# A change to a kernel

A Trainium2 kernel in raw Bass. Each change is traced through the code before it is run; then its result is given, and at the end why.

## The inputs

From the reference program:

~~~python
kernel_name = 'mk_recurrent_d1_jaxref_r8_1e2448'
~~~

The reference program's inputs, by name, type and shape:

~~~text
L0_attn_hidden_states: float32 [2, 512, 512]
L0_attn_in_proj_w: float32 [18560, 512]
L0_attn_conv_w: float32 [10240, 1, 4]
L0_attn_conv_b: float32 [10240]
L0_attn_dt_bias: float32 [128]
L0_attn_D: float32 [128]
L0_attn_norm_w: float32 [8192]
L0_attn_out_proj_w: float32 [512, 8192]
L0_ffn_w1: int32 [5504, 64]
L0_ffn_s1: float32 [11008]
L0_ffn_w2: int32 [5504, 64]
L0_ffn_s2: float32 [11008]
L0_ffn_w3: int32 [5504, 64]
L0_ffn_s3: float32 [11008]
~~~

## The kernel

This version passes the check below. Parts that the changes do not touch are left out, as marked.

~~~python
from contextlib import ExitStack
import concourse.bass as bass
from concourse import mybir
ALU = mybir.AluOpType
ACT = mybir.ActivationFunctionType
F32 = mybir.dt.float32
R32 = mybir.dt.float32r
I32 = mybir.dt.int32
BF16 = mybir.dt.bfloat16
P = 128
SEQS, SEQ, DIM = 2, 512, 512
KT = DIM // P
HEADS, HD = 128, 64
GROUPS, CHUNK = 8, 128
INTER = HEADS * HD
GCH = INTER // GROUPS
HALF = GCH // 2
HH = HALF // HD
NC = SEQ // CHUNK
TT = SEQS * SEQ // P
CONVS = GCH // P + 2
STEPS = 2 * NC
BODIES = SEQS * GROUPS
JOBS = CONVS + 2
NQ = 6
Q_DT, Q_DEC, Q_DR, Q_ECS, Q_CS, Q_CD = range(NQ)
EPS = 1e-5
DT_MIN, DT_MAX = 0.001, 100.0
HIDDEN = 1376
MT = HIDDEN // P
MREST = HIDDEN - MT * P
X_POS = [0, 2, 4, 5, 6, 7, 8, 9]
B_POS, C_POS = 1, 3
X_JOB = [0, 2, 4, 5, 7, 9, 10, 11]
B_JOB, C_JOB, G_JOB, BT_JOB = 1, 3, 6, 8
class Body:
    def __init__(self, n, seq, group):
        self.n, self.seq, self.group = n, seq, group
    def plus(self, d):
        if isinstance(self.n, int):
            return Body(self.n + d, (self.n + d) // GROUPS, (self.n + d) % GROUPS)
        return Body(self.n + d, self.seq, self.group + d)
    def exists(self):
        return not isinstance(self.n, int) or 0 <= self.n < BODIES
    def is_number(self, n):
        return isinstance(self.n, int) and self.n == n
def at(body, s, d):
    s += d
    return body.plus(s // STEPS), s % STEPS
def wait(eng, sem, count):
    if isinstance(count, int) and count <= 0:
        return
    eng.wait_ge(sem, count)
FILL, DRAIN = Body(-1, 0, 0), Body(BODIES, 0, 0)
# ... lines 55 to 67 left out
def build(nc, x, w_conv, w_gate, w_out, w_dt, conv_p, norm_p, head_p, consts, w1q, w1s, w3q, w3s,
# ... lines 69 to 71 left out
    cs_d = nc.dram_tensor("cs_d", (TT, HEADS, CHUNK), F32).ap()
    hp_d = nc.dram_tensor("hp_d", (SEQS, 2 * GROUPS, P, NQ, NC, HH), F32).ap()
    mamba_d = nc.dram_tensor("mamba_d", (TT, P, DIM), F32).ap()
    with ExitStack() as ctx:
        def sem(name):
            return ctx.enter_context(nc.semaphore(name))
        def alloc(stack, name, shape, dt=F32):
            return stack.enter_context(nc.sbuf_tensor(name, [P] + shape, dt))
# ... lines 80 to 83 left out
        main = ExitStack()
# ... lines 85 to 89 left out
        sig = alloc(main, "sig", [SEQ])
        b_t = alloc(main, "b_t", [SEQ])
        c_t = alloc(main, "c_t", [SEQ])
        cw_all = alloc(main, "cw_all", [GROUPS, CONVS, 5])
        nw_all = alloc(main, "nw_all", [GROUPS, 8])
        cw = alloc(main, "cw", [CONVS, 5])
        nw = alloc(main, "nw", [8])
        gate_hi = [alloc(main, f"gate_hi{h}", [KT, HALF], R32) for h in range(2)]
        gate_lo = [alloc(main, f"gate_lo{h}", [KT, HALF], R32) for h in range(2)]
        raw_o = alloc(main, "raw_o", [DIM])
        xt = alloc(main, "xt", [8, SEQ])
        gm = alloc(main, "gm", [NC, CHUNK])
        b_tok = alloc(main, "b_tok", [NC, P])
        gate2 = alloc(main, "gate2", [2, HALF])
        lm = alloc(main, "lm", [HH, CHUNK])
        cs_row = alloc(main, "cs_row", [HH, CHUNK])
        hp = [alloc(main, f"hp{h}", [NQ, NC, HH]) for h in range(2)]
        xdt = alloc(main, "xdt", [2, HALF])
        rstd_in = alloc(main, "rstd_in", [2, NC])
        rstd = alloc(main, "rstd", [NC])
        neg_half = alloc(main, "neg_half", [8])
        four_eps = alloc(main, "four_eps", [1])
        pre = ExitStack()
        x_in = alloc(pre, "x_in", [TT, DIM])
        stage = alloc(pre, "stage", [2 * GROUPS, NQ, NC, HH])
        wdt_raw = alloc(pre, "wdt_raw", [KT, P])
        wdt_hi = alloc(pre, "wdt_hi", [KT, P], R32)
        qt = [alloc(pre, f"qt{q}", [TT, CHUNK]) for q in range(NQ)]
        wdt_lo = alloc(pre, "wdt_lo", [KT, P], R32)
        heads = alloc(pre, "heads", [3])
        bn = alloc(pre, "bn", [TT, 6])
        mv = alloc(pre, "mv", [TT, 2])
        ln_r = alloc(pre, "ln_r", [TT])
        ones = alloc(pre, "ones", [CHUNK])
        pre.close()
        wout_hi, wout_lo = [], []
        for h in range(2):
# ... lines 127 to 155 left out
        bank = [ctx.enter_context(nc.psum_tensor(f"bank{i}", [P, 512], F32)) for i in range(8)]
        ps_a, ps_g, ps_t, ps_yoff, ps_ydiag, ps_s, ps_o = bank[0:2], *bank[2:8]
# ... lines 158 to 176 left out
        init_p = sem("init_p")
# ... lines 178 to 185 left out
        a_done = sem("a_done")
        a_free = sem("a_free")
        cw_half = sem("cw_half")
        cw_done, nw_done = sem("cw_done"), sem("nw_done")
        tap0 = sem("tap0")
        taps = sem("taps")
        th_done = sem("th_done")
        sig_done = sem("sig_done")
        conv_done = sem("conv_done")
        chi_done = sem("chi_done")
        clo_done = sem("clo_done")
        gm_done = sem("gm_done")
        tx_done = sem("tx_done")
# ... lines 199 to 212 left out
        rv_done = sem("rv_done")
# ... lines 214 to 221 left out
        gate_done = sem("gate_done")
        tg_done = sem("tg_done")
        g2_done = sem("g2_done")
# ... lines 225 to 246 left out
        N_CHAIN_ACT = 3 * SEQS + 1 + TT
        def store_out(sp, t):
            sp.wait_ge(r2_done, t + 1)
            sp.dma_start(out_t[t], fh[:, t % 2, :]).then_inc(o_out[t % 2], 16)
        @block.sync
        def _(sp):
# ... lines 253 to 258 left out
            sp.dma_start(mask[:, :], consts[1]).then_inc(small_in, 16)
            sp.dma_start(cw_all[:, :, :, :], conv_p).then_inc(small_in, 16)
            sp.dma_start(nw_all[:, :, :], norm_p).then_inc(small_in, 16)
            def load_conv(body, pos):
                wait(sp, wlo_c, CONVS * body.n + pos - 1)
                sp.dma_start(raw_c[:, pos % 2, :], w_conv[body.group, pos]).then_inc(rawc_in[pos % 2], 16)
            def load_gate(body, pos):
                wait(sp, wlo_g, 8 * body.n + pos)
                sp.dma_start(raw_g[:, :], w_gate[body.group, pos]).then_inc(rawg_in, 16)
            def load_out(body, pos):
                wait(sp, wlo_o, 8 * body.n + pos)
                sp.dma_start(raw_o[:, :], w_out[body.group, pos]).then_inc(rawo_in, 16)
            def load_hp(body, h):
                wait(sp, t_done, STEPS * (body.n - 1) + NC * h + NC)
                wait(sp, xd_done, STEPS * (body.n - 1) + NC * h + NC)
                sp.dma_start(hp[h][:, :, :, :], hp_d[body.seq, 2 * body.group + h]).then_inc(hp_in[h], 16)
            def load_row(body, s):
                wait(sp, seg_done, HH * (STEPS * body.n + s))
                sp.dma_start(cs_row[:, :, :],
                             cs_d[NC * body.seq + s % NC,
                                  bass.ds(2 * HH * body.group + HH * (s // NC), HH), :].partition_broadcast(P)
                             ).then_inc(row_in, 16)
# ... lines 281 to 315 left out
            def load_up(m, m_rows):
                for i, (wq, ws) in enumerate(((w1q, w1s), (w3q, w3s))):
                    wait(sp, flo_done[i], m)
                    v = [t[:, :].rearrange("p (k j) -> p k j", k=KT)[:, :, 0:m_rows] for t in (q_raw[i], q_s[i])]
                    sp.dma_start(v[0], wq[:, :, bass.ds(m * P, m_rows)]).then_inc(q_in[i], 16)
                    sp.dma_start(v[1], ws[:, :, bass.ds(m * P, m_rows)]).then_inc(q_in[i], 16)
            def load_down(m, m_rows):
                wait(sp, flo_done[2], m)
                sp.dma_start(q_raw[2][0:m_rows, :], w2q[bass.ds(m * P, m_rows), :]).then_inc(q_in[2], 16)
                sp.dma_start(q_s[2][0:m_rows, :], w2s[bass.ds(m * P, m_rows), :]).then_inc(q_in[2], 16)
            def ahead(s):
                if s == 2:
                    sp.wait_ge(a_done, JOBS * (BODIES - 1) + X_JOB[7] + 1)
                    load_up(0, P)
                    load_down(0, P)
                    sp.dma_start(shl[:, :], shifts[0]).then_inc(sh_in, 16)
                    sp.dma_start(shr[:, :], shifts[1]).then_inc(sh_in, 16)
                if s == 5:
                    load_up(1, P)
# ... lines 335 to 337 left out
            def load_q(m, k, rows):
                load_up(m, rows)
                load_down(m - 1, P)
# ... lines 341 to 356 left out
        def _(pe):
            def project(body, pos, job, w):
                pe.wait_ge(wlo_c, CONVS * body.n + pos + 1)
                wait(pe, a_free, JOBS * body.n + job - 1)
                t = slice(body.seq * SEQ, (body.seq + 1) * SEQ)
                split_mm(pe, ps_a[job % 2][:, :], [
                    (conv_hi[w][:, k, :], conv_lo[w][:, k, :], xn_hi[:, k, t], xn_lo[:, k, t])
                    for k in range(KT)]).then_inc(a_done, 1)
            def step(body, s):
                n = STEPS * body.n + s
# ... lines 367 to 371 left out
                if pv.exists():
                    pe.wait_ge(yg_done, n)
                    wait(pe, xdt_done, n + 1 if body.exists() else n)
                    for k in range(4):
                        mm = pe.transpose(ps_t[:, k * P:(k + 1) * P], yt[:, (s - 1) % 2, k * P:(k + 1) * P],
# ... lines 377 to 379 left out
                if body.exists():
# ... lines 381 to 388 left out
                    if c > 0:
                        if s == 1:
                            pe.wait_ge(clo_done, body.n + 1)
                        pe.wait_ge(slo_done, 6 * body.n + 3 * h + c)
                        l = slice(c * CHUNK, (c + 1) * CHUNK)
                        mm = split_mm(pe, ps_yoff[:, :], [(c_hi[:, l], c_lo[:, l], state_hi[:, :], state_lo[:, :])])
                    mm.then_inc(y_done, 1)
                bd, k = at(body, s, 5)
                if bd.exists() and k < 2:
                    project(bd, (B_POS, C_POS)[k], (B_JOB, C_JOB)[k], 2)
                if nx.exists() and s == 7:
                    wait(pe, a_free, JOBS * nx.n + BT_JOB - 1)
                    for cc in range(NC):
                        t = slice(cc * CHUNK, (cc + 1) * CHUNK)
                        mm = pe.transpose(ps_a[BT_JOB % 2][:, t], b_t[:, t], ident[:, :])
                    mm.then_inc(a_done, 1)
                bd, s1 = at(body, s, 1)
                if bd.exists():
                    hg = s1 // NC
                    if s1 % NC == 0:
                        pe.wait_ge(wlo_g, 8 * bd.n + 4 * hg + 4)
                    if bd.is_number(0) and s1 == 0:
                        pe.wait_ge(qt_ev, NQ * (SEQS - 1) + 1)
                    wait(pe, g2_done, n)
                    t = slice(bd.seq * SEQ + (s1 % NC) * P, bd.seq * SEQ + (s1 % NC + 1) * P)
                    split_mm(pe, ps_g[:, :], [
                        (xn_hi[:, k, t], xn_lo[:, k, t], gate_hi[hg][:, k, :], gate_lo[hg][:, k, :])
                        for k in range(KT)]).then_inc(gate_done, 1)
                if pv.exists():
                    hp_ = ps // NC
                    if ps % NC == 0:
                        pe.wait_ge(wlo_o, 8 * pv.n + 4 * hp_ + 4)
                    pe.wait_ge(ylo_done, n)
                    pp, s2 = at(body, s, -2)
                    if pp.exists():
                        pe.wait_ge((part0_done, part_done)[s2 // NC], NC * pp.n + s2 % NC + 1)
                    split_mm(pe, ps_o[:, :], [
                        (y_hi[:, k, :], y_lo[:, k, :], wout_hi[hp_][:, k, :], wout_lo[hp_][:, k, :])
                        for k in range(4)]).then_inc(o_done, 1)
                if body.exists() and c < NC - 1:
                    if s == 0:
                        pe.wait_ge(a_free, JOBS * body.n + BT_JOB + 1)
                    pe.wait_ge(xw_done, n + 1)
                    wait(pe, s_done, 6 * body.n + 3 * h + c)
                    pe.matmul(ps_s[:, :], b_tok[:, c, :], xw[:, :], start=True, stop=True).then_inc(st_done, 1)
                if bd.exists():
                    if s1 % NC == 0:
                        pe.wait_ge(conv_done, CONVS * bd.n + X_POS[4 * (s1 // NC) + 3] + 1)
                    if bd.is_number(0) and s1 == 0:
                        pe.wait_ge(qt_ev, NQ * (SEQS - 1) + 2)
                    wait(pe, ylo_done, n)
                    for k in range(4):
                        mm = pe.transpose(ps_t[:, k * P:(k + 1) * P],
                                          xt[:, 4 * (s1 // NC) + k, (s1 % NC) * P:(s1 % NC + 1) * P], ident[:, :])
                    mm.then_inc(tx_done, 1)
                if nx.exists() and s == 6:
                    pe.wait_ge(conv_done, CONVS * nx.n + C_POS + 1)
                    wait(pe, a_free, JOBS * nx.n + G_JOB - 1)
                    for cc in range(NC):
                        t = slice(cc * CHUNK, (cc + 1) * CHUNK)
                        mm = pe.matmul(ps_a[G_JOB % 2][:, t], b_t[:, t], c_t[:, t], start=True, stop=True)
                    mm.then_inc(a_done, 1)
            pe.wait_ge(small_in, 16 * 5)
            for t in range(TT):
# ... lines 453 to 478 left out
            def up(m, k, rows, b, i):
                t = slice(b * SEQ, (b + 1) * SEQ)
                pe.wait_ge(flo_done[i], m + 1)
                wait(pe, fm_done, 2 * m - 2 + b)
                mm = split_mm(pe, bank[4 * k + 2 * b + i][0:rows, :], [
                    (up_hi[i][k][:, kk, 0:rows], up_lo[i][k][:, kk, 0:rows], xn_hi[:, kk, t], xn_lo[:, kk, t])
                    for kk in range(KT)])
                if i == 1:
                    mm.then_inc(up_done, 1)
            def ahead(s):
                if s == 5:
                    pe.wait_ge(a_free, JOBS * (BODIES - 1) + X_JOB[7] + 1)
                    up(0, 0, P, 0, 0)
                if s == 6:
                    up(0, 0, P, 0, 1)
                if s == 7:
                    pe.wait_ge(g2_done, STEPS * BODIES)
                    up(0, 0, P, 1, 0)
            over_bodies(pe, step, ahead)
            up(0, 0, P, 1, 1)
            pe.wait_ge(acc_done, 4 * BODIES)
            def tile(m, k, rows):
                for b in range(SEQS):
                    for i in range(2):
                        up(m, k, rows, b, i)
# ... lines 504 to 520 left out
        def _(act):
            def step(body, s):
                n = STEPS * body.n + s
                pp, s2 = at(body, s, -2)
                if pp.exists() and s2 < NC:
# ... lines 526 to 528 left out
                    wait(act, acc_done, NC * (pp.n - 1) + s2 + 1)
                    act.activation(part[:, s2, :], ps_o[:, :], ACT.Copy).then_inc(part0_done, 1)
                if s == 0 and body.exists():
                    act.wait_ge(conv_done, CONVS * body.n + C_POS + 1)
                    wait(act, y_done, n)
                    act.activation(c_hi[:, :], c_t[:, :], ACT.Copy).then_inc(chi_done, 1)
                weights(body, s)
                work(body, s)
            def conv_weights(pieces):
                for bd, pos in pieces:
                    if bd.exists():
                        w = conv_slot(pos)
                        act.wait_ge(rawc_in[pos % 2], 16 * ((CONVS // 2) * bd.n + pos // 2 + 1))
                        wait(act, a_done, conv_slot_uses(bd, pos))
                        act.activation(conv_hi[w][:, :, :], raw_c[:, pos % 2, :].rearrange("p (k j) -> p k j", k=KT),
                                       ACT.Copy).then_inc(whi_c, 1)
            def weights(body, s):
                conv_weights(conv_pieces(body, s))
                bd, pos = gate_piece(body, s)
                if bd.exists():
                    act.wait_ge(rawg_in, 16 * (8 * bd.n + pos + 1))
                    wait(act, gate_done, STEPS * (bd.n - 1) + NC * (pos // 4) + NC)
                    act.activation(gate_hi[pos // 4][:, pos % 4, :], raw_g[:, :], ACT.Copy).then_inc(whi_g, 1)
                bd, pos = out_piece(body, s)
                if bd.exists():
                    if bd.is_number(0) and pos == 0:
                        act.wait_ge(xnt_done, TT)
                    if bd.is_number(0) and pos == 4:
                        act.wait_ge(cs_out, 16)
                        act.wait_ge(qt_tr, NQ * SEQS)
                    act.wait_ge(rawo_in, 16 * (8 * bd.n + pos + 1))
                    if pos == 0:
                        act.wait_ge(nw_done, bd.n + 1)
                    act.activation(raw_o[:, :], raw_o[:, :], ACT.Copy, scale=nw[:, pos:pos + 1]).then_inc(wn_o, 1)
                    act.wait_ge(wn_o, 8 * bd.n + pos + 1)
                    wait(act, o_done, STEPS * (bd.n - 1) + NC * (pos // 4) + NC)
                    act.activation(wout_hi[pos // 4][:, pos % 4, :], raw_o[:, :], ACT.Copy).then_inc(whi_o, 1)
            def last_tap(bd, pos, job):
                ci = CONVS * bd.n + pos
                if pos == 0:
                    act.wait_ge(cw_done, bd.n + 1)
                act.wait_ge(a_done, JOBS * bd.n + job + 1)
                wait(act, conv_done, ci - 1)
                act.activation(z[:, pos % 2, :], ps_a[job % 2][:, :], ACT.Identity, scale=cw[:, pos, 3:4],
                               bias=cw[:, pos, 4:5]).then_inc(tap0, 1)
            def sigmoid(bd, pos):
                ci = CONVS * bd.n + pos
                act.wait_ge(taps, 3 * (ci + 1))
                wait(act, conv_done, ci)
                act.activation(sig[:, :], z[:, pos % 2, :], ACT.Tanh).then_inc(th_done, 1)
                act.wait_ge(th_done, ci + 1)
                act.activation(sig[:, :], sig[:, :], ACT.Copy, bias=1.0).then_inc(sig_done, 1)
            def work(body, s):
                n = STEPS * body.n + s
                pv, ps = at(body, s, -1)
                if pv.exists() and ps % NC < NC - 1:
                    act.wait_ge(s_done, 6 * pv.n + 3 * (ps // NC) + ps % NC + 1)
                    wait(act, y_done, n)
                    act.activation(state_hi[:, :], state[:, :], ACT.Copy).then_inc(shi_done, 1)
                cb, k = at(body, s, 5)
                if cb.exists():
                    last_tap(cb, X_POS[k], X_JOB[k])
                if pv.exists():
                    act.wait_ge(ty_done, n)
                    wait(act, o_done, n - 1)
                    act.activation(y_hi[:, :, :], ps_t[:, :].rearrange("p (k j) -> p k j", k=4),
                                   ACT.Copy).then_inc(yhi_done, 1)
                if pv.exists():
                    act.wait_ge(yg_done, n)
                    wait(act, sq_done, n - 1)
                    wait(act, rv_done, 3 * (4 * pv.n + max(ps - NC, 0)))
                    act.activation(junk[:, :], yt[:, (s - 1) % 2, :], ACT.Square,
                                   scale=GCH ** -0.5,
                                   accum_out=rstd_in[:, ps // NC, ps % NC:ps % NC + 1]).then_inc(sq_done, 1)
                if cb.exists():
                    if k in (1, 2):
                        sigmoid(cb, (B_POS, C_POS)[k - 1])
                    sigmoid(cb, X_POS[k])
                if cb.exists() and k == 1:
                    last_tap(cb, C_POS, C_JOB)
                bd, s1 = at(body, s, 1)
                if bd.exists():
                    act.wait_ge(seg_done, HH * (n + 2))
                    act.activation(lm[:, :, :], lm[:, :, :], ACT.Exp).then_inc(exp_done, 1)
                    act.wait_ge(gate_done, n + 2)
                    wait(act, yg_done, n)
                    act.activation(gate2[:, s1 % 2, :], ps_g[:, :], ACT.Tanh, scale=0.5).then_inc(tg_done, 1)
                if cb.exists() and k == 0:
                    last_tap(cb, B_POS, B_JOB)
                if not body.is_number(-1):
                    conv_weights(late_pieces(body, s))
            for t in range(TT):
                act.wait_ge(xnt_done, t + 1)
                act.activation(xn_hi[:, :, t * P:(t + 1) * P],
                               ps_a[t % 2][:, :].rearrange("p (k j) -> p k j", k=KT), ACT.Copy).then_inc(xnhi_done, 1)
            act.wait_ge(wdt_in, 16)
            act.activation(wdt_hi[:, :, :], wdt_raw[:, :, :], ACT.Copy).then_inc(wdt_s, 1)
            weights(FILL, 2)
            weights(FILL, 3)
            half = [slice(NC * b, NC * (b + 1)) for b in range(SEQS)]
            for b in range(SEQS):
                act.wait_ge(dtp_done, b + 1)
                act.activation(qt[Q_DEC][:, half[b], :].rearrange("p c l -> p (c l)"), (ps_s, ps_o)[b][:, :],
                               ACT.Abs, bias=heads[:, 0:1]).then_inc(pa, 1)
            for b in range(SEQS):
                act.wait_ge(pa, b + 1)
                act.activation(qt[Q_DR][:, half[b], :], qt[Q_DEC][:, half[b], :], ACT.Exp, scale=-1.0).then_inc(pa, 1)
            for b in range(SEQS):
                act.wait_ge(pa, SEQS + b + 1)
                act.activation(qt[Q_ECS][:, half[b], :], qt[Q_DR][:, half[b], :], ACT.Ln, bias=1.0).then_inc(pa, 1)
            conv_weights(late_pieces(FILL, 3))
            weights(FILL, 4)
# ... lines 641 to 644 left out
            for c in range(TT):
                act.activation(qt[Q_DEC][:, c, :], qt[Q_CS][:, c, :], ACT.Exp, bias=qt[Q_CS][:, c, CHUNK - 1:CHUNK],
                               scale=-1.0).then_inc(pa, 1)
            weights(FILL, 5)
            work(FILL, 4)
            for b in range(SEQS):
# ... lines 651 to 655 left out
                for q in range(NQ):
                    i = NQ * b + q
                    act.wait_ge(qt_tr, i + 1)
                    act.activation(stage[:, :, q, :, :].rearrange("p u c h -> p c u h"),
                                   qt_bank[q][:, :].rearrange("p (c u h) -> p c u h", c=NC, h=HH),
                                   ACT.Copy).then_inc(qt_ev, 1)
                act.wait_ge(qt_ev, NQ * (b + 1))
                act.dma_start(hp_d[b].rearrange("u p q c h -> p u (q c h)"),
                              stage[:, :, :, :, :].rearrange("p u q c h -> p u (q c h)")).then_inc(hp_out, 16)
            work(FILL, 7)
            def unpack(m, k, rows, parts):
                for i in parts:
                    act.wait_ge(val_done[i], m + 1)
                    if i < 2:
                        wait(act, up_done, 2 * m - 2)
                        act.activation(up_hi[i][k][:, :, 0:rows],
                                       q_s[i][:, :].rearrange("p (k j) -> p k j", k=KT)[:, :, 0:rows],
                                       ACT.Copy).then_inc(fhi_done[i], 1)
                    else:
                        act.activation(w2_hi[0:rows, m, :], q_s[i][0:rows, :], ACT.Copy).then_inc(fhi_done[i], 1)
            def ahead(s):
                if s == 3:
                    act.wait_ge(conv_done, CONVS * BODIES)
                    act.wait_ge(wlo_g, 8 * BODIES)
                if s in (3, 4):
                    unpack(0, 0, P, UP[s - 3:s - 2])
                if s == 7:
                    unpack(1, 1, P, UP)
# ... lines 684 to 686 left out
            def hidden(m, k, rows):
                for b in range(SEQS):
                    act.wait_ge(up_done, 2 * m + b + 1)
                    wait(act, fm_done, 2 * m + b - 1)
                    act.activation(fa[0:rows, b, :], bank[4 * k + 2 * b][0:rows, :], ACT.Silu).then_inc(fs_done, 1)
                for b in range(SEQS):
                    act.wait_ge(fm_done, 2 * m + b + 1)
                    act.activation(h_hi[0:rows, m, b * SEQ:(b + 1) * SEQ], fh[0:rows, b, :],
                                   ACT.Copy).then_inc(hhi_done, 1)
            staggered(act, unpack, hidden)
            for t in range(TT):
                act.wait_ge(dn_done, t + 1)
                if t == 0:
                    act.wait_ge(hlo_done, 2 * (MT + 1))
                wait(act, o_out[t % 2], 16 * (t // 2))
                act.activation(fh[:, t % 2, :], bank[4 + t % 4][:, :], ACT.Silu).then_inc(g_done, 1)
        @block.vector
        def _(dve):
            def step(body, s):
                n = STEPS * body.n + s
                c, h = s % NC, s // NC
                nx = body.plus(1)
                if s == 3 and nx.exists():
                    if nx.is_number(0):
                        dve.wait_ge(cw_half, 1)
                    wait(dve, tap0, CONVS * nx.n)
                    wait(dve, taps, 3 * CONVS * nx.n)
                    dve.tensor_copy(cw[:, :, :], cw_all[:, nx.group, :, :]).then_inc(cw_done, 1)
                if s == (3 if nx.is_number(0) else 5) and nx.exists():
                    wait(dve, wn_o, 8 * nx.n)
                    dve.tensor_copy(nw[:, :], nw_all[:, nx.group, :]).then_inc(nw_done, 1)
                if body.exists():
                    dve.wait_ge(tx_done, n + 1)
                    if c == 0:
                        dve.wait_ge(hp_in[h], 16 * (body.n + 1))
                    wait(dve, y_done, n - 1)
                    wait(dve, xd_done, n - 1)
                    dve.tensor_tensor(by_head(xdt[:, s % 2, :]), by_head(ps_t[:, :]), column(hp[h], Q_DT, c),
                                      ALU.mult).then_inc(xdt_done, 1)
                pv, ps = at(body, s, -1)
                pc, ph = ps % NC, ps // NC
                if pv.exists() and pc < NC - 1:
# ... lines 729 to 735 left out
                    else:
                        dve.wait_ge(sd_done, 4 * pv.n + 2 * ph + pc)
                        dve.tensor_tensor(state[:, :], ps_s[:, :], state[:, :], ALU.add).then_inc(s_done, 1)
                def conv(bd, pos, job):
                    ci = CONVS * bd.n + pos
                    dve.wait_ge(tap0, ci + 1)
                    for d in range(1, 4):
                        if d > 1:
                            dve.wait_ge(taps, 3 * ci + d - 1)
                        ins = dve.scalar_tensor_tensor(z[:, pos % 2, d:SEQ], ps_a[job % 2][:, 0:SEQ - d],
                                                       cw[:, pos, 3 - d:4 - d], z[:, pos % 2, d:SEQ],
                                                       ALU.mult, ALU.add)
                        ins.then_inc(taps, 1)
                    dve.wait_ge(taps, 3 * ci + 3)
                    dve.sem_inc(a_free, 1)
                if s == 0 and body.exists():
                    dve.wait_ge(a_done, JOBS * body.n + BT_JOB + 1)
                    wait(dve, st_done, 6 * body.n)
                    dve.tensor_copy(b_tok[:, :, :], ps_a[BT_JOB % 2][:, :].rearrange("p (c n) -> p c n", c=NC)
# ... lines 755 to 759 left out
                if pp.exists() and s2 >= NC:
                    c2 = s2 - NC
                    dve.wait_ge(o_done, n - 1)
                    dve.wait_ge(part0_done, NC * pp.n + c2 + 1)
                    dve.tensor_tensor(part[:, c2, :], ps_o[:, :], part[:, c2, :], ALU.add).then_inc(part_done, 1)
                if s == 7 and nx.exists():
                    dve.wait_ge(a_done, JOBS * nx.n + G_JOB + 1)
                    wait(dve, sc_done, n + 1)
                    dve.tensor_tensor(gm[:, :, :], ps_a[G_JOB % 2][:, :].rearrange("p (c l) -> p c l", c=NC),
# ... lines 769 to 782 left out
                if body.exists():
# ... lines 784 to 788 left out
                    else:
                        t0 = 6 * body.n + 3 * h + c
                        dve.tensor_tensor(by_head(yt[:, s % 2, :]), by_head(ps_yoff[:, :]),
                                          column(hp[h], Q_ECS, c), ALU.mult).then_inc(t0_done, 1)
                        dve.wait_ge(t0_done, t0)
                        dve.tensor_tensor(yt[:, s % 2, :], ps_ydiag[:, :], yt[:, s % 2, :], ALU.add
# ... lines 795 to 811 left out
                if pp.exists() and s2 >= NC:
                    dve.wait_ge(part_done, NC * pp.n + c2 + 1)
                    dve.wait_ge(rv_done, 3 * (NC * pp.n + c2 + 1))
                    dve.wait_ge(zero_done, 2 * (pp.seq + 1))
                    wait(dve, acc_done, NC * pp.n + c2)
                    dve.scalar_tensor_tensor(acc[:, c2, :], part[:, c2, :], rstd[:, c2:c2 + 1],
                                             acc[:, c2, :], ALU.mult, ALU.add).then_inc(acc_done, 1)
                if cb.exists() and k == 1:
                    conv(cb, C_POS, C_JOB)
                if bd.exists():
                    dve.wait_ge(exp_done, n + 2)
                    if s1 == 0:
                        dve.wait_ge(a_free, JOBS * bd.n + G_JOB + 1)
                    dve.tensor_tensor(lm[:, :, :], lm[:, :, :], gm[:, c1, :].unsqueeze(1).broadcast_to((P, HH, CHUNK)),
                                      ALU.mult).then_inc(sc_done, 1)
                    dve.wait_ge(tg_done, n + 2)
                    dve.scalar_tensor_tensor(gate2[:, s1 % 2, :], gate2[:, s1 % 2, :], 1.0, ps_g[:, :], ALU.add,
                                             ALU.mult).then_inc(g2_done, 1)
            for b in range(SEQS):
                for t in range(NC * b, NC * b + NC):
                    dve.wait_ge(x_in_s[t], 16)
                    dve.bn_stats(bn[:, t, :], x_in[:, t, :]).then_inc(bn_done, 1)
                for t in range(NC * b, NC * b + NC):
                    dve.wait_ge(bn_done, NC * b + t + 1)
                    dve.bn_aggr(mv[:, t, :], bn[:, t, :]).then_inc(bn_done, 1)
            for b in range(SEQS):
                dve.wait_ge(lnr_done, 2 * b + 2)
                for t in range(NC * b, NC * b + NC):
                    dve.tensor_scalar(x_in[:, t, :], x_in[:, t, :], mv[:, t, 0:1], ln_r[:, t:t + 1], ALU.subtract,
                                      ALU.mult).then_inc(xn_done, 1)
            dve.wait_ge(small_in, 16 * 5)
            dve.tensor_scalar(cw_all[:, :, :, :], cw_all[:, :, :, :], 0.5, None, ALU.mult).then_inc(cw_half, 1)
            dve.memset(ones[:, :], 1.0).then_inc(pd, 1)
            for t in range(TT):
                dve.wait_ge(xnhi_done, t + 1)
                o = slice(t * P, (t + 1) * P)
                dve.tensor_tensor(xn_lo[:, :, o], ps_a[t % 2][:, :].rearrange("p (k j) -> p k j", k=KT),
                                  xn_hi[:, :, o].bitcast(F32), ALU.subtract).then_inc(xnlo_done, 1)
            dve.wait_ge(wdt_s, 1)
            dve.tensor_tensor(wdt_lo[:, :, :], wdt_raw[:, :, :], wdt_hi[:, :, :].bitcast(F32),
                              ALU.subtract).then_inc(wdtlo_s, 1)
            step(FILL, 2)
            n_pd = 1
            half = [slice(NC * b, NC * (b + 1)) for b in range(SEQS)]
            for b in range(SEQS):
                dve.wait_ge(pa, b + 1)
                dve.tensor_scalar(qt[Q_DT][:, half[b], :].rearrange("p c l -> p (c l)"), (ps_s, ps_o)[b][:, :],
                                  heads[:, 0:1], 0.0, ALU.add, ALU.max).then_inc(pd, 1)
            n_pd += SEQS
            for b in range(SEQS):
                dve.wait_ge(pa, 2 * SEQS + b + 1)
                dve.wait_ge(pd, 2 + b)
                dve.tensor_tensor(qt[Q_DT][:, half[b], :], qt[Q_DT][:, half[b], :], qt[Q_ECS][:, half[b], :],
                                  ALU.add).then_inc(pd, 1)
            n_pd += SEQS
            for b in range(SEQS):
# ... lines 868 to 871 left out
            dve.wait_ge(pd, n_pd)
            dve.tensor_scalar(qt[Q_CD][:, :, :], qt[Q_DT][:, :, :], heads[:, 2:3], None, ALU.mult).then_inc(pd, 1)
            n_pd += 1
            dve.wait_ge(pd, n_pd)
            for c in range(TT):
                dve.tensor_tensor_scan(qt[Q_CS][:, c, :], ones[:, :], qt[Q_CD][:, c, :], 0.0, ALU.mult,
                                       ALU.add).then_inc(pd, 1)
            n_pd += TT
            assert n_pd == 4 * SEQS + TT
            step(FILL, 3)
            for b in range(SEQS):
# ... lines 883 to 886 left out
                dve.tensor_scalar(qt[Q_DR][:, half[b], :], qt[Q_DR][:, half[b], :], heads[:, 1:2], None,
                                  ALU.mult).then_inc(pd, 1)
                dve.wait_ge(pa, 3 * SEQS + 1)
                dve.tensor_copy(qt[Q_CD][:, half[b], :],
# ... lines 891 to 896 left out
            def unpack(m, k, rows, parts):
# ... lines 898 to 912 left out
                for i in parts:
                    cols = ([t[:, :].rearrange("p (k j) -> p k j", k=KT)[:, :, 0:rows] for t in (q_raw[i], q_s[i])]
                            if i < 2 else [q_raw[i][0:rows, :], q_s[i][0:rows, :]])
                    dve.wait_ge(nib_done[i], 2 * m + 2)
                    dve.tensor_tensor(cols[1], cols[0], cols[1], ALU.mult).then_inc(val_done[i], 1)
            def ahead(s):
                if s in (3, 4):
                    unpack(0, 0, P, UP[s - 3:s - 2])
                if s == 7:
                    unpack(1, 1, P, UP)
            over_bodies(dve, step, ahead)
            unpack(0, 0, P, DOWN)
            def hidden(m, k, rows):
                for b in range(SEQS):
                    dve.wait_ge(fs_done, 2 * m + b + 1)
                    wait(dve, hlo_done, 2 * m + b - 1)
                    dve.tensor_tensor(fh[0:rows, b, :], bank[4 * k + 2 * b + 1][0:rows, :], fa[0:rows, b, :],
                                      ALU.mult).then_inc(fm_done, 1)
            staggered(dve, unpack, hidden)
            for t in range(TT):
                dve.wait_ge(g_done, t + 1)
                dve.wait_ge(s_in[t % 2], 32 * (t // 2 + 1))
                dve.tensor_tensor(fh[:, t % 2, :], fh[:, t % 2, :], fa[:, t % 2, :], ALU.mult).then_inc(r1_done, 1)
        @block.gpsimd
        def _(pool):
            pool.memset(neg_half[:, :], -0.5).then_inc(init_p, 1)
            pool.memset(four_eps[:, :], 4 * EPS).then_inc(init_p, 1)
            for b in range(SEQS):
                t = slice(NC * b, NC * b + NC)
                pool.wait_ge(bn_done, 2 * NC * (b + 1))
                pool.tensor_scalar(ln_r[:, t], mv[:, t, 1], EPS, None, ALU.add).then_inc(lnr_done, 1)
                if b == 0:
                    pool.wait_ge(init_p, 2)
                pool.wait_ge(lnr_done, 2 * b + 1)
                pool.tensor_tensor(ln_r[:, t], ln_r[:, t], neg_half[:, t], ALU.pow).then_inc(lnr_done, 1)
            def conv_weights(pieces):
                for bd, pos in pieces:
                    if bd.exists():
                        w = conv_slot(pos)
                        pool.wait_ge(whi_c, CONVS * bd.n + pos + 1)
                        pool.wait_ge(rawc_in[pos % 2], 16 * ((CONVS // 2) * bd.n + pos // 2 + 1))
                        wait(pool, a_done, conv_slot_uses(bd, pos))
                        pool.tensor_tensor(conv_lo[w][:, :, :],
                                           raw_c[:, pos % 2, :].rearrange("p (k j) -> p k j", k=KT),
                                           conv_hi[w][:, :, :].bitcast(F32), ALU.subtract).then_inc(wlo_c, 1)
            def weights(body, s):
                conv_weights(conv_pieces(body, s))
                bd, pos = gate_piece(body, s)
                if bd.exists():
                    pool.wait_ge(whi_g, 8 * bd.n + pos + 1)
                    pool.tensor_tensor(gate_lo[pos // 4][:, pos % 4, :], raw_g[:, :],
                                       gate_hi[pos // 4][:, pos % 4, :].bitcast(F32), ALU.subtract).then_inc(wlo_g, 1)
                bd, pos = out_piece(body, s)
                if bd.exists():
                    pool.wait_ge(whi_o, 8 * bd.n + pos + 1)
                    pool.tensor_tensor(wout_lo[pos // 4][:, pos % 4, :], raw_o[:, :],
                                       wout_hi[pos // 4][:, pos % 4, :].bitcast(F32), ALU.subtract).then_inc(wlo_o, 1)
            def step(body, s):
                n = STEPS * body.n + s
                c, h = s % NC, s // NC
                if body.exists():
                    pool.wait_ge(xdt_done, n + 1)
                    wait(pool, st_done, 6 * body.n + 3 * h + c)
                    if c == 0:
                        pool.wait_ge(hp_in[h], 16 * (body.n + 1))
                    pool.tensor_tensor(by_head(xw[:, :]), by_head(xdt[:, s % 2, :]), column(hp[h], Q_DEC, c),
                                       ALU.mult).then_inc(xw_done, 1)
                    wait(pool, tadd_done, n)
                    pool.tensor_tensor(by_head(xd[:, :]), by_head(xdt[:, s % 2, :]), column(hp[h], Q_DR, c),
                                       ALU.mult).then_inc(xd_done, 1)
                    if c in (1, 2):
                        pool.wait_ge(slo_done, 6 * body.n + 3 * h + c)
                        pool.tensor_tensor(by_head(state[:, :]), by_head(state[:, :]), column(hp[h], Q_CD, c),
                                           ALU.mult).then_inc(sd_done, 1)
                weights(body, s)
                work(body, s)
            def work(body, s):
                n = STEPS * body.n + s
                def silu(bd, pos, dst):
                    pool.wait_ge(sig_done, CONVS * bd.n + pos + 1)
                    pool.tensor_tensor(dst, z[:, pos % 2, :], sig[:, :], ALU.mult).then_inc(conv_done, 1)
                cb, k = at(body, s, 5)
                if cb.exists() and k in (1, 2):
                    if k == 1:
                        wait(pool, a_done, JOBS * (cb.n - 1) + BT_JOB + 1)
                    else:
                        wait(pool, clo_done, cb.n)
                    silu(cb, (B_POS, C_POS)[k - 1], (b_t, c_t)[k - 1][:, :])
                if cb.exists():
                    wait(pool, tx_done, STEPS * (cb.n - 1) + NC * (k // 4) + NC)
                    silu(cb, X_POS[k], xt[:, k, :])
                if body.exists():
                    pool.wait_ge(t_done, n + 1)
                    pool.wait_ge(xd_done, n + 1)
                    pool.tensor_tensor(yt[:, s % 2, :], yt[:, s % 2, :], xd[:, :], ALU.add).then_inc(tadd_done, 1)
                    pool.wait_ge(g2_done, n + 1)
                    pool.wait_ge(tadd_done, n + 1)
                    pool.tensor_tensor(yt[:, s % 2, :], yt[:, s % 2, :], gate2[:, s % 2, :], ALU.mult).then_inc(yg_done, 1)
                    if s == 0:
                        pool.wait_ge(chi_done, body.n + 1)
                        wait(pool, y_done, n)
                        pool.tensor_tensor(c_lo[:, :], c_t[:, :], c_hi[:, :].bitcast(F32),
                                           ALU.subtract).then_inc(clo_done, 1)
                pv, ps = at(body, s, -1)
                if pv.exists() and ps >= NC:
                    r = 4 * pv.n + ps - NC
                    cc = slice(ps - NC, ps - NC + 1)
                    pool.wait_ge(sq_done, n)
                    wait(pool, acc_done, r - NC + 2)
                    pool.tensor_tensor(rstd[:, cc], rstd_in[:, 0, cc], rstd_in[:, 1, cc], ALU.add).then_inc(rv_done, 1)
                    pool.wait_ge(rv_done, 3 * r + 1)
                    pool.tensor_tensor(rstd[:, cc], rstd[:, cc], four_eps[:, :], ALU.add).then_inc(rv_done, 1)
                    pool.wait_ge(rv_done, 3 * r + 2)
                    pool.tensor_tensor(rstd[:, cc], rstd[:, cc], neg_half[:, 0:1], ALU.pow).then_inc(rv_done, 1)
                if not body.is_number(-1):
                    conv_weights(late_pieces(body, s))
            weights(FILL, 2)
            weights(FILL, 3)
            conv_weights(late_pieces(FILL, 3))
            for s in range(3, STEPS - 1):
                weights(FILL, s + 1)
                work(FILL, s)
            work(FILL, 7)
            def unpack(m, k, rows, parts):
                for i in parts:
                    pool.wait_ge(fhi_done[i], m + 1)
                    if i < 2:
                        v = q_s[i][:, :].rearrange("p (k j) -> p k j", k=KT)[:, :, 0:rows]
                        pool.tensor_tensor(up_lo[i][k][:, :, 0:rows], v, up_hi[i][k][:, :, 0:rows].bitcast(F32),
                                           ALU.subtract).then_inc(flo_done[i], 1)
                    else:
                        pool.tensor_tensor(w2_lo[0:rows, m, :], q_s[i][0:rows, :], w2_hi[0:rows, m, :].bitcast(F32),
                                           ALU.subtract).then_inc(flo_done[i], 1)
            def ahead(s):
                if s in (3, 4):
                    unpack(0, 0, P, UP[s - 3:s - 2])
                if s == 7:
                    unpack(1, 1, P, UP)
# ... lines 1051 to 1053 left out
            def hidden(m, k, rows):
                for b in range(SEQS):
                    t = slice(b * SEQ, (b + 1) * SEQ)
                    pool.wait_ge(hhi_done, 2 * m + b + 1)
                    pool.tensor_tensor(h_lo[0:rows, m, t], fh[0:rows, b, :], h_hi[0:rows, m, t].bitcast(F32),
                                       ALU.subtract).then_inc(hlo_done, 1)
            staggered(pool, unpack, hidden)
            for t in range(TT):
                pool.wait_ge(r1_done, t + 1)
                pool.tensor_tensor(fh[:, t % 2, :], fh[:, t % 2, :], q_s[t % 2][:, :], ALU.add).then_inc(r2_done, 1)
N_CHAIN_DVE = 4 * SEQS + TT + 3
def split_mm(pe, dst, terms):
    for i, (a_hi, a_lo, b_hi, b_lo) in enumerate(terms):
        pe.matmul(dst, a_hi, b_hi, start=(i == 0), stop=False)
        pe.matmul(dst, a_hi, b_lo, start=False, stop=False)
        mm = pe.matmul(dst, a_lo, b_hi, start=False, stop=(i == len(terms) - 1))
    return mm
def by_head(ap):
    return ap.rearrange("p (h d) -> p h d", d=HD)
def column(hp, q, c):
    return hp[:, q, c, :].unsqueeze(2).broadcast_to((P, HH, HD))
def conv_slot(pos):
    return 2 if pos in (B_POS, C_POS) else X_POS.index(pos) % 2
def conv_slot_uses(body, pos):
    if pos == B_POS:
        return JOBS * (body.n - 1) + C_JOB + 1
    if pos == C_POS:
        return JOBS * body.n + B_JOB + 1
    k = X_POS.index(pos)
    return JOBS * body.n + X_JOB[k - 2] + 1 if k >= 2 else JOBS * (body.n - 1) + X_JOB[k + 6] + 1
def conv_pieces(body, s):
    bd, k = at(body, s, 6)
    return [(bd, X_POS[k])] + ([(bd, B_POS)] if k == 0 else [])
def late_pieces(body, s):
    bd, k = at(body, s, 6)
    return [(bd, C_POS)] if k == 1 else []
def gate_piece(body, s):
    return at(body, s, 5)
def out_piece(body, s):
    return at(body, s, 3)
def over_tiles(eng, tile, first=1):
    if first == 1:
        tile(1, 1, P)
    with eng.Fori(1, MT // 2) as i:
        for k in range(2):
            tile(i * 2 + k, k, P)
    tile(MT, MT % 2, MREST)
UP, DOWN = (0, 1), (2,)
def staggered(eng, unpack, hidden):
    hidden(0, 0, P)
    with eng.Fori(1, MT // 2) as i:
        for k in range(2):
            unpack(i * 2 + k, k, P, UP)
            unpack(i * 2 + (k - 1), 1 - k, P, DOWN)
            hidden(i * 2 + (k - 1), 1 - k, P)
    unpack(MT, MT % 2, MREST, UP)
    unpack(MT - 1, (MT - 1) % 2, P, DOWN)
    hidden(MT - 1, (MT - 1) % 2, P)
    unpack(MT, MT % 2, MREST, DOWN)
    hidden(MT, MT % 2, MREST)
def kernel(**inputs):
# ... lines 1115 to 1124 left out
    def conv_order(x, b, c, axis):
        parts = np.split(x, 8, axis)
        return np.concatenate([parts[0], b, parts[1], c] + parts[2:], axis)
# ... lines 1128 to 1133 left out
    cb = cwb[INTER:INTER + GROUPS * P].reshape(GROUPS, 1, P, 5)
    cc = cwb[INTER + GROUPS * P:].reshape(GROUPS, 1, P, 5)
# ... lines 1136 to 1140 left out
    def up(w, s):
        q = w.reshape(HIDDEN, KT, 64).transpose(2, 1, 0)
        sc = s.reshape(HIDDEN, KT, 2).transpose(2, 1, 0)
        return (np.broadcast_to(q[None], (2, 64, KT, HIDDEN)).reshape(P, KT, HIDDEN),
                np.broadcast_to(sc[:, None], (2, 64, KT, HIDDEN)).reshape(P, KT, HIDDEN))
# ... lines 1146 to 1157 left out
    for name, v in ins.items():
        arrays[name + "_dram"] = v = keep(v)
        args[name] = nc.dram_tensor(name + "_dram", v.shape, mybir.dt.from_np(v.dtype), kind="ExternalInput").ap()
    args["out"] = nc.dram_tensor("out_dram", (SEQS, SEQ, DIM), F32, kind="ExternalOutput").ap()
# ... lines 1162 to 1164 left out
~~~

## The check

Each version is built for the chip and then run in the instruction-level simulator with its race detector on. The run must end, and the outputs must be finite and agree with the reference within bounds. A version can fail by a data race, a semaphore race, a deadlock, NaN or inf, wrong values, a read of memory that it has not written, or a refusal by the build. The simulator fills memory that was never written with NaN and refuses most reads of bytes that still belong to an earlier tile.

## Change 1, to the kernel above

~~~diff
--- before.py
+++ after.py
@@ -108,7 +108,7 @@
         rstd_in = alloc(main, "rstd_in", [2, NC])
         rstd = alloc(main, "rstd", [NC])
         neg_half = alloc(main, "neg_half", [8])
-        four_eps = alloc(main, "four_eps", [1])
+        eps_c = alloc(main, "eps_c", [1])
         pre = ExitStack()
         x_in = alloc(pre, "x_in", [TT, DIM])
         stage = alloc(pre, "stage", [2 * GROUPS, NQ, NC, HH])
@@ -409,7 +409,7 @@
                         pe.wait_ge(wlo_g, 8 * bd.n + 4 * hg + 4)
                     if bd.is_number(0) and s1 == 0:
                         pe.wait_ge(qt_ev, NQ * (SEQS - 1) + 1)
-                    wait(pe, g2_done, n)
+                    wait(pe, g2_done, n + 1)
                     t = slice(bd.seq * SEQ + (s1 % NC) * P, bd.seq * SEQ + (s1 % NC + 1) * P)
                     split_mm(pe, ps_g[:, :], [
                         (xn_hi[:, k, t], xn_lo[:, k, t], gate_hi[hg][:, k, :], gate_lo[hg][:, k, :])
@@ -571,13 +571,9 @@
                 wait(act, conv_done, ci - 1)
                 act.activation(z[:, pos % 2, :], ps_a[job % 2][:, :], ACT.Identity, scale=cw[:, pos, 3:4],
                                bias=cw[:, pos, 4:5]).then_inc(tap0, 1)
-            def sigmoid(bd, pos):
-                ci = CONVS * bd.n + pos
-                act.wait_ge(taps, 3 * (ci + 1))
-                wait(act, conv_done, ci)
-                act.activation(sig[:, :], z[:, pos % 2, :], ACT.Tanh).then_inc(th_done, 1)
-                act.wait_ge(th_done, ci + 1)
-                act.activation(sig[:, :], sig[:, :], ACT.Copy, bias=1.0).then_inc(sig_done, 1)
+            def silu(bd, pos, dst):
+                act.wait_ge(taps, 3 * (CONVS * bd.n + pos + 1))
+                act.activation(dst, z[:, pos % 2, :], ACT.Silu).then_inc(conv_done, 1)
             def work(body, s):
                 n = STEPS * body.n + s
                 pv, ps = at(body, s, -1)
@@ -600,10 +596,15 @@
                     act.activation(junk[:, :], yt[:, (s - 1) % 2, :], ACT.Square,
                                    scale=GCH ** -0.5,
                                    accum_out=rstd_in[:, ps // NC, ps % NC:ps % NC + 1]).then_inc(sq_done, 1)
+                if cb.exists() and k in (1, 2):
+                    if k == 1:
+                        wait(act, a_done, JOBS * (cb.n - 1) + BT_JOB + 1)
+                    else:
+                        wait(act, clo_done, cb.n)
+                    silu(cb, (B_POS, C_POS)[k - 1], (b_t, c_t)[k - 1][:, :])
                 if cb.exists():
-                    if k in (1, 2):
-                        sigmoid(cb, (B_POS, C_POS)[k - 1])
-                    sigmoid(cb, X_POS[k])
+                    wait(act, tx_done, STEPS * (cb.n - 1) + NC * (k // 4) + NC)
+                    silu(cb, X_POS[k], xt[:, k, :])
                 if cb.exists() and k == 1:
                     last_tap(cb, C_POS, C_JOB)
                 bd, s1 = at(body, s, 1)
@@ -612,7 +613,7 @@
                     act.activation(lm[:, :, :], lm[:, :, :], ACT.Exp).then_inc(exp_done, 1)
                     act.wait_ge(gate_done, n + 2)
                     wait(act, yg_done, n)
-                    act.activation(gate2[:, s1 % 2, :], ps_g[:, :], ACT.Tanh, scale=0.5).then_inc(tg_done, 1)
+                    act.activation(gate2[:, s1 % 2, :], ps_g[:, :], ACT.Silu).then_inc(g2_done, 1)
                 if cb.exists() and k == 0:
                     last_tap(cb, B_POS, B_JOB)
                 if not body.is_number(-1):
@@ -707,8 +708,6 @@
                 c, h = s % NC, s // NC
                 nx = body.plus(1)
                 if s == 3 and nx.exists():
-                    if nx.is_number(0):
-                        dve.wait_ge(cw_half, 1)
                     wait(dve, tap0, CONVS * nx.n)
                     wait(dve, taps, 3 * CONVS * nx.n)
                     dve.tensor_copy(cw[:, :, :], cw_all[:, nx.group, :, :]).then_inc(cw_done, 1)
@@ -824,9 +823,6 @@
                         dve.wait_ge(a_free, JOBS * bd.n + G_JOB + 1)
                     dve.tensor_tensor(lm[:, :, :], lm[:, :, :], gm[:, c1, :].unsqueeze(1).broadcast_to((P, HH, CHUNK)),
                                       ALU.mult).then_inc(sc_done, 1)
-                    dve.wait_ge(tg_done, n + 2)
-                    dve.scalar_tensor_tensor(gate2[:, s1 % 2, :], gate2[:, s1 % 2, :], 1.0, ps_g[:, :], ALU.add,
-                                             ALU.mult).then_inc(g2_done, 1)
             for b in range(SEQS):
                 for t in range(NC * b, NC * b + NC):
                     dve.wait_ge(x_in_s[t], 16)
@@ -840,7 +836,6 @@
                     dve.tensor_scalar(x_in[:, t, :], x_in[:, t, :], mv[:, t, 0:1], ln_r[:, t:t + 1], ALU.subtract,
                                       ALU.mult).then_inc(xn_done, 1)
             dve.wait_ge(small_in, 16 * 5)
-            dve.tensor_scalar(cw_all[:, :, :, :], cw_all[:, :, :, :], 0.5, None, ALU.mult).then_inc(cw_half, 1)
             dve.memset(ones[:, :], 1.0).then_inc(pd, 1)
             for t in range(TT):
                 dve.wait_ge(xnhi_done, t + 1)
@@ -936,7 +931,7 @@
         @block.gpsimd
         def _(pool):
             pool.memset(neg_half[:, :], -0.5).then_inc(init_p, 1)
-            pool.memset(four_eps[:, :], 4 * EPS).then_inc(init_p, 1)
+            pool.memset(eps_c[:, :], EPS).then_inc(init_p, 1)
             for b in range(SEQS):
                 t = slice(NC * b, NC * b + NC)
                 pool.wait_ge(bn_done, 2 * NC * (b + 1))
@@ -988,19 +983,6 @@
                 work(body, s)
             def work(body, s):
                 n = STEPS * body.n + s
-                def silu(bd, pos, dst):
-                    pool.wait_ge(sig_done, CONVS * bd.n + pos + 1)
-                    pool.tensor_tensor(dst, z[:, pos % 2, :], sig[:, :], ALU.mult).then_inc(conv_done, 1)
-                cb, k = at(body, s, 5)
-                if cb.exists() and k in (1, 2):
-                    if k == 1:
-                        wait(pool, a_done, JOBS * (cb.n - 1) + BT_JOB + 1)
-                    else:
-                        wait(pool, clo_done, cb.n)
-                    silu(cb, (B_POS, C_POS)[k - 1], (b_t, c_t)[k - 1][:, :])
-                if cb.exists():
-                    wait(pool, tx_done, STEPS * (cb.n - 1) + NC * (k // 4) + NC)
-                    silu(cb, X_POS[k], xt[:, k, :])
                 if body.exists():
                     pool.wait_ge(t_done, n + 1)
                     pool.wait_ge(xd_done, n + 1)
@@ -1021,7 +1003,7 @@
                     wait(pool, acc_done, r - NC + 2)
                     pool.tensor_tensor(rstd[:, cc], rstd_in[:, 0, cc], rstd_in[:, 1, cc], ALU.add).then_inc(rv_done, 1)
                     pool.wait_ge(rv_done, 3 * r + 1)
-                    pool.tensor_tensor(rstd[:, cc], rstd[:, cc], four_eps[:, :], ALU.add).then_inc(rv_done, 1)
+                    pool.tensor_tensor(rstd[:, cc], rstd[:, cc], eps_c[:, :], ALU.add).then_inc(rv_done, 1)
                     pool.wait_ge(rv_done, 3 * r + 2)
                     pool.tensor_tensor(rstd[:, cc], rstd[:, cc], neg_half[:, 0:1], ALU.pow).then_inc(rv_done, 1)
                 if not body.is_number(-1):
~~~

### Trace

1. Hunks in diff order.
 - `four_eps` becomes `eps_c`, same shape `[1]`.
 - PE's wait before writing `ps_g` goes from `g2_done` n to n + 1.
 - ACT `sigmoid` (two activations on `sig`, semaphores `th_done` and `sig_done`) becomes `silu`, which writes `dst` from `z` and increments `conv_done`.
 - ACT `work` gains the waits on `a_done`, `clo_done` and `tx_done`, with destinations `b_t`, `c_t` and `xt`.
 - ACT gate: Tanh with `tg_done` becomes Silu with `g2_done`.
 - DVE loses the `cw_half` wait, the gate op with its `tg_done` wait, and the halving of `cw_all`.
 - Pool: the memset value becomes EPS, the `silu` block goes, and the `rstd` add reads `eps_c`.

2. Values of the convolution. Before, `cw_all` (taps and bias) was halved, so z = v/2 and (tanh(v/2) + 1)·v/2 = v·sigmoid(v). Now z = v and Silu(v) is the same number. Both sides of the factor moved: the `0.5` op is gone and so is the `bias=1.0` op.

3. Values of the gate. Before, (tanh(g/2) + 1)·g = 2·silu(g), so `yt` was doubled, its mean square was four times larger, and 4·EPS kept the ratio. Now `yt` is single and EPS is added. (m + e)^-0.5·y equals (4m + 4e)^-0.5·2y. The Square scale `GCH ** -0.5` needs no change. `ACT.Silu` is already used in the tail of this kernel on PSUM and writes F32 SBUF. ScalarE may read PSUM by the Trainium skill's PSUM page.

4. Who writes the new name before its read? `pool.memset(eps_c[:, :], EPS).then_inc(init_p, 1)` is followed by `pool.wait_ge(init_p, 2)` at b = 0, ahead of every `rstd` add. Nothing printed still uses `four_eps`.

5. `cw_all` without `cw_half`. The copy into `cw` for body 0 is in DVE `step(FILL, 3)`. DVE passes `dve.wait_ge(small_in, 16 * 5)` before the `ones` memset, and that is before the step. The DMA data has landed, and the removed in-place op leaves no write to order. `pd` did not count the removed op, so `n_pd` still equals 4·SEQS + TT.

6. `ps_g` (bank 2). PE step n writes gate item n + 1, and the old content is item n. Its only reader is now ACT, whose count after item n is n + 1.
 - n = -1: the wait on 0 is skipped, first gate item.
 - n = 0: it waits for 1, which ACT gives in `work(FILL, 7)`.
 - n = 10: it waits for 11, from ACT step 9.
 - Last gate, item 127, n = 126: it waits for 127.
 - Tail: `pe.wait_ge(g2_done, STEPS * BODIES)` waits for 128 before bank 2 is reused, and items 0..127 give 128.
 Matmul and ACT read never meet on the bank. A cycle? ACT step n waits `gate_done` n + 2 from PE step n, which wants `g2_done` n + 1 from ACT step n - 1. The chain goes backwards each time.

7. `gate2` slot (n + 1) % 2 was last read by Pool for item n - 1. `wait(act, yg_done, n)` covers it. Pool reads item n after `g2_done` n + 1. Only ACT increments the semaphore, so its values are unambiguous.

8. `conv_done` order on ACT: k = 0 gives pos 0; k = 1 gives 1 then 2; k = 2 gives 3 then 4; k = 3..7 give 5..9. That is in count order. ACT now waits on its own increments in `last_tap`; are they all issued earlier?
 - Pos 2 (k = 1) needs 1, issued at k = 0.
 - Pos 3 comes after both silus of k = 1 and needs 2, while 3 are issued.
 - Pos 4 (k = 2) needs 3, issued.
 - Pos 5 needs 4, and 5 are issued.
 - The next body's pos 0 needs 9 of 10.
 None waits on a later instruction. The same waits keep a `z` slot from being overwritten before its silu has read it. Silu itself follows `taps` 3·(ci + 1).

9. Destinations.
 - `xt[:, k]` for body b + 1: at s = 3, k = 0 it waits `tx_done` 8b + 4, item s1 = 3, made in PE step s = 2. At s = 7, k = 4 it waits 8b + 8, made in PE step 6. That PE transpose itself needs conv counts only when s1 % 4 is 0: pos 5 (count 6) at s = 7, issued by ACT at s = 6; pos 9 (count 10) at s = 3, issued at s = 2. No cycle appears.
 - `b_t` waits for the previous BT job; PE completes matmuls in order, so the earlier G job is covered too.
 - `c_t` waits `clo_done` cb.n, Pool's read. The G matmul of the previous body is covered because ACT already passed `a_done` for later jobs in `last_tap`. ACT's own `c_hi` read preceded `clo_done` through `chi_done`.
 - Body 0: all three counts are at or below 0 and are skipped.

10. What did the removed DVE `tg_done` wait carry? It came after ACT's Square, so it could be what protected `yt`. DVE step n + 1 writes slot (n - 1) % 2, whose last ACT reader is the Square of item n - 1 in ACT step n. DVE step n still waits `exp_done` n + 2, and ACT issues Exp after that Square. ScalarE is strict FIFO by the Trainium skill's PSUM page, and the Square itself waited `yg_done` n, so Pool's writes are covered too. Lines 784 to 788 are left out, but the printed wait suffices.

11. What did Pool lose? `xw` waits `st_done`, `xd` waits `tadd_done`, `conv_lo` waits `a_done`, `gate_lo` and `wout_lo` follow `whi_g`/`whi_o` after ACT's matmul waits, and `c_lo` waits `chi_done` and `y_done`. `rstd` waits `acc_done`. None leaned on `sig_done`.

12. Tail. ACT `ahead(3)` waits `conv_done` 160. The last conv, k = 7, is issued at s = 2 of the last body, so this self-wait is met. It also covers its own reads of `z`. `over_bodies` is left out; other `conv_done` consumers there cannot be checked.

13. Forecast. The riskiest new access is PE's overwrite of `ps_g` while ACT's Silu reads it, closed by `wait(pe, g2_done, n + 1)`. The moved writes to `xt` are closed by the `tx_done` wait, and the scale factors cancel. No fault was found, so a pass is expected; the remainder of doubt lies in the left-out lines.

Verdict before the run: it passes the check (chance of passing: 90 in 100).

### Result

The version passed the check.

## Why change 1 passed

A near version failed with a data race:

~~~text
PsumBankConflict: PSUM bank conflict (core 0): PE WRITE(bank2) and the earlier Activation READ(bank2) both use PSUM bank 2, partitions 0-31, and nothing orders them: the earlier instruction is Activation instruction #74 and engine PE is only synchronized with Activation instructions through #73.
Prior Instruction I-5719 : ACT Activation wait:S[gate_done]>=1 out=[dt.float32@gate2_set:[[1024, 128], [1, 512]]] in=[dt.float32@bank2_set:[[512, 128], [1, 512]], 0, 1, 0] func=ActivationFunctionType.Silu  update:S[g2_done]++1
[cut]
~~~

From that version to this one:

~~~diff
--- before.py
+++ after.py
@@ -410,5 +410,5 @@
                     if bd.is_number(0) and s1 == 0:
                         pe.wait_ge(qt_ev, NQ * (SEQS - 1) + 1)
-                    wait(pe, g2_done, n)
+                    wait(pe, g2_done, n + 1)
                     t = slice(bd.seq * SEQ + (s1 % NC) * P, bd.seq * SEQ + (s1 % NC + 1) * P)
                     split_mm(pe, ps_g[:, :], [
~~~

The weakest spot is `ps_g`, which is bank 2. PE step n writes gate item n + 1 over item n. Its last reader, ACT's `ACT.Silu` for item n, raises `g2_done` to n + 1, so `wait(pe, g2_done, n + 1)` orders the overwrite after that read. No wait circle forms: that read is in ACT step n - 1, whose `gate_done` wait is met by PE step n - 1.

The near version waits only for n. Its message names an ACT Silu with `wait:S[gate_done]>=1`, which is item 0. The PE write is likely item 1, at n = 0, where `wait` skips a count of 0. PE was ordered only through Activation #73, the instruction before the Silu, #74.

The starting kernel also used n. There the last reader was DVE's gate op, itself after ACT's Tanh through `tg_done`. PE's `wait(pe, xdt_done, n + 1 if body.exists() else n)` implied that the earlier DVE op was done for n of 1 and up. At n = 0 the covering wait is likely among the left-out lines. The change removed that DVE op, so DVE's progress no longer shows that the Silu has finished.

The deciding rule comes from the code and the message. The Trainium skill's PSUM page adds that two engines on one bank and quadrant at once collide. The near version was not run on a chip.

The trace in hindsight. The forecast was right. Step 6 decided it: items counted against `g2_done` at n = -1, 0, 10 and 126, each recounted and correct. Steps 8 and 9 give the right `conv_done` order and `tx_done` counts, and step 10 finds the `exp_done` wait that still covers `yt`. Step 3's "writes F32 SBUF" for the tail's Silu rests on allocations left out, though `gate2` itself is printed as F32. Step 12 says that `over_bodies` is unseen. The pass settles those doubts for the simulator only. Step 6 never says why waiting for n was enough before the change, which is the link that the near version exposes.

To carry over. When a buffer's last reader moves from one engine to another, recount the writer's wait against the new reader's increments from the first trip. A count that is one short may have been covered by other waits on the old engine.
